# A change to a kernel

A Trainium2 kernel in raw Bass. Each change is traced through the code before it is run; then its result is given, and at the end why.

## The inputs

The reference program's inputs, by name, type and shape:

~~~text
L0_attn_x: float32 [4, 512, 128]
L0_attn_Wq: float32 [128, 128]
L0_attn_bq: float32 [128]
L0_attn_Wk: float32 [128, 128]
L0_attn_bk: float32 [128]
L0_attn_Wv: float32 [128, 128]
L0_attn_bv: float32 [128]
L0_attn_Wo: float32 [128, 128]
L0_attn_bo: float32 [128]
L0_attn_rel_key: float32 [256, 8]
L0_ffn_w_gate: int32 [384, 128]
L0_ffn_w_up: int32 [384, 128]
L0_ffn_w_down: int32 [128, 384]
L1_attn_qW: float32 [4, 32, 32]
L1_attn_qb: float32 [4, 32]
L1_attn_kW: float32 [4, 32, 32]
L1_attn_kb: float32 [4, 32]
L1_attn_vW: float32 [4, 32, 32]
L1_attn_vb: float32 [4, 32]
L1_attn_oW: float32 [4, 32, 32]
L1_attn_ob: float32 [4, 32]
L1_attn_J: float32 [128]
L1_ffn_gate_w: float32 [8, 128]
L1_ffn_w1: float32 [512, 8, 128]
L1_ffn_b1: float32 [8, 512]
L1_ffn_w2: float32 [128, 8, 512]
L1_ffn_b2: float32 [8, 128]
~~~

## The kernel

This version passes the check below. Parts that the changes do not touch are left out, as marked.

~~~python
import numpy as np
import concourse.bass as bass
from concourse import mybir
from contextlib import ExitStack
class Signal:
    def __init__(self, sem, per):
        self.sem, self.per = sem, per
    def at(self, batch, n):
        return batch * self.per + n
def build_sandwich(nc, X, Wq, bq, Wk, bk, Wv, bv, Wo, bo, rel_key, w_gate, w_up, w_down,
                   qW, qb, kW, kb, vW, vb, oW, ob, J, gate_w, w1, b1, w2, b2, out):
    f32, f32r, i32, u32 = mybir.dt.float32, mybir.dt.float32r, mybir.dt.int32, mybir.dt.uint32
    ALU = mybir.AluOpType
    ACT = mybir.ActivationFunctionType
    AXX = mybir.AxisListType.X
    B, S, E = X.shape
    P = 128
    T = S // P
    NREL, D = rel_key.shape
    H = E // D
    OCT = 2
    HO = H // OCT
    QB = 8
    QS = 2 * QB
    NST = S // QS
    SPT = P // QS
    BPT = P // QB
    RR = QB * D
    HID = w_gate.shape[0]
    FT = HID // P
    NF, NE, _ = w1.shape
    MF = NF // P
    GH = 4
    HG = H // GH
    GR = GH * D
    KC = S // P
    NCH = HG * KC * GH
    QD = E // 4
    SCALE = float(D) ** -0.5
    DEQ = 1.0 / 127.0
    LN_EPS, QN_EPS = 1e-5, 1e-6
    MASKED = -1e30
    TWO_PI = 2.0 * np.pi
    GELU_C, GELU_S = 0.044715, float(np.sqrt(2.0 / np.pi))
    NB = 4
    UP_BANKS, DOWN_BANKS = (0, 5), (6, 7)
    NUP = len(UP_BANKS)
    SLOTS = 2 * GH
    NT = (2 * S + NE * (P - 1)) // P
    ROWS = NT * P
    assert HO * D == RR == 64 and HO == QB and E == P
    AM, QV, QS_BANK, B7 = 4, 5, 6, 7
    FILLS = {"H": (2, 4, 6, 8, 10),
             "F": (0, 5, 7, 9, 11, 13, 15, 17, 19, 25, 27, 29, 31, 33, 35), "N": (0, 2, 7, 9, 14)}
    RANKED = 14
    LAST = B - 1
    BY_GELU = LAST - 1
    NX = NT + 4
    def plan(quat_first=False):
        SL = 2 * NST
        other = [[] for _ in range((B + 2) * SL)]
        def put(r, first, stage, b, n, every=1):
            if 0 <= b < B:
                for k in range(n):
                    other[r * SL + first + k * every].append((stage, b))
        for r in range(B + 2):
            a, f, q = r, r - 1, r - 2
            late = 2 if q >= 1 else 0
            put(r, 0, "Q", q - 1, 5)
            if a < B:
                put(r, 2, "R", a, 1)
                put(r, 14, "R", a, 1)
                put(r, 30, "R", a, 1)
            put(r, 0, "A", a - 1, 6)
            put(r, 6, "N", q - 1, 2)
            if a < B:
                put(r, 6 + late, "F", f, 7)
                put(r, 17 + late, "F", f, 17)
                put(r, 34 + late, "F", f, 1)
                put(r, 38 + late, "F", f, 12)
            else:
                put(r, 8, "F", f, 5)
                put(r, 16, "F", f, 20)
                put(r, 39, "F", f, 12)
            if a == 0:
                put(r, 1, "W", 0, 46)
            if a + 1 < B:
                put(r, 41, "H", a + 1, 2)
                put(r, 47, "H", a + 1, 10)
                put(r, 52, "R", a + 1, 1)
            put(r, 52, "S", f, 1)
            put(r, SL - 1, "S", f, 1)
            if q - 1 == 0:
                put(r, 52, "N", 0, 20)
            if q - 1 == 1:
                put(r, 51, "N", 1, 5)
                put(r, 59, "N", 1, 15)
                put(r, 30, "X", 0, NX, 2)
            if q - 1 == 2:
                put(r, 10, "N", 2, 5)
                put(r, 18, "N", 2, 15)
                put(r, 17, "X", 1, NX, 2)
                put(r, 33, "C", 0, 4, 3)
                put(r, 50, "C", 0, 4)
        for stage in "HHIHHIHHRHHIHHHH":
            yield (stage, 0)
        for r in range(B + 2):
            a, q = r, r - 2
            if a < B:
                yield ("A", a)
            for s in range(SL):
                now = [("A", a)] if a < B else []
                quat = [("Q", q)] if 0 <= q < B else []
                yield from quat + now if quat_first else now + quat
                yield from other[r * SL + s]
        yield from [("Q", LAST)] * 5
        for k in range(RANKED):
            yield ("N", LAST)
            if 2 <= k <= 6 or k >= RANKED - 2:
                yield ("X", LAST - 1)
        for k in range(NE):
            yield ("D", LAST)
            yield from [("X", LAST - 1)] * (3, 3, 3, 3, 0, 0, 0, 0)[k]
            yield from [("C", LAST - 2)] * (2, 2, 2, 2, 0, 0, 0, 0)[k]
            yield from [("C", LAST - 1)] * (0, 0, 0, 0, 0, 4, 2, 2)[k]
        yield ("D", LAST)
    UP_APART = 1
    def up_apart(stage, b, piece):
        return stage == "F" and b == LAST and piece in (9, 13, 17)
    TURNS = {"H": (2,), "F": (5, 25), "N": (7,)}
    fill_no, turn_no, met, scattered_by = {}, {}, {}, {}
    for stage, b in plan():
        piece = met.get((stage, b), 0)
        met[stage, b] = piece + 1
        if piece in FILLS.get(stage, ()) and not up_apart(stage, b, piece):
            fill_no[stage, b, piece] = len(fill_no)
        if piece in TURNS.get(stage, ()):
            turn_no[stage, b, piece] = len(turn_no)
            if stage == "N" and b < LAST:
                scattered_by[len(turn_no)] = b + 1
    PREP = [("gate_up", 0), ("gate_up", 1), ("down", 2), ("small", None)]
    PREP += [(kind, e) for e in range(NE) for kind in ("w1", "w2")]
    NPREP = len(PREP)
    def take(stages, quat_first=False):
        begun = {}
        for stage, b in plan(quat_first):
            if stage in stages:
                if (stage, b) not in begun:
                    begun[stage, b] = stages[stage](b)
                next(begun[stage, b], None)
    ctx = ExitStack()
    with ctx:
        nc.disable_value_cache = True
        def sb(name, shape, dt=f32):
            return ctx.enter_context(nc.sbuf_tensor(name, shape, dt))
        def sem(name):
            return ctx.enter_context(nc.semaphore(name))
        ident = sb("ident", [P, P])
        ones = sb("ones", [1, P])
        eighth_mask = sb("eighth_mask", [P, QB])
        ahead_mask = sb("ahead_mask", [P, QS])
        ahead_pick = sb("ahead_pick", [P, 2, QB, HO])
        same_part = sb("same_part", [P, P])
        signs = sb("signs", [P, 4])
# ... lines 165 to 193 left out
        steps = sb("steps", [P, S // P])
        x_all = sb("x_all", [P, B, T, E])
        stats = sb("stats", [P, T, 6])
        moments = sb("moments", [P, T, 2])
# ... lines 198 to 210 left out
        with ExitStack() as shared:
            b1_two = shared.enter_context(nc.sbuf_tensor("b1_two", [P, NE, P], f32r))
            b1_pick = shared.enter_context(nc.sbuf_tensor("b1_pick", [P, MF * P], f32r))
            b1_tile = shared.enter_context(nc.sbuf_tensor("b1_tile", [P, 4, P], f32r))
# ... lines 215 to 225 left out
        v2_two = sb("v2_two", [P, 2, T, H, D + 1])
        late = sb("late", [P, (SLOTS + 3) * S])
        head_probs = late[:, 0:SLOTS * S].rearrange("p (a s) -> p a s", a=SLOTS)
        outT2 = late[:, SLOTS * S:(SLOTS + 1) * S]
        attn2 = late[:, (SLOTS + 1) * S:(SLOTS + 2) * S].rearrange("p (t e) -> p t e", t=T)
        attnT2 = late[:, (SLOTS + 2) * S:(SLOTS + 3) * S]
        den2 = sb("den2", [P, T, GH])
        moe_h = late[:, 0:2 * MF * S].rearrange("p (a f s) -> p a f s", a=2, f=MF)
        acc = attn2
        gates_T = outT2[0:NE, :].rearrange("p (t s) -> p t s", t=T)
        y_out = attnT2.rearrange("p (t e) -> p t e", t=T)
        w1_in = late[:, 0:MF * NE * P].rearrange("p (m e d) -> p m e d", m=MF, e=NE)
        o0 = MF * NE * P
        wf_in = late[:, o0:o0 + 3 * HID].rearrange("p (w n) -> p w n", w=3)
        o0 += 3 * HID
        rel_rep = late[:, o0:o0 + 2 * P].rearrange("p (a o d i) -> p a o d i", a=NREL // P, o=OCT, d=D)
        rel_first = late[:, o0 + 2 * P:o0 + 3 * P].rearrange("p (h d) -> p h d", h=H)
        assert o0 + 3 * P == (SLOTS + 3) * S
        qbias_in = hid[0:1, 0, :].rearrange("a (m w o) -> a m w o", m=4, w=4)
        qbias_row = hid[0:1, 1, :].rearrange("a (m w o) -> a m w o", m=4, w=4)
        j_row, j_turn = hid[0:1, 2, 0:P], hid[0:1, 2, P:2 * P]
        with ExitStack() as shared:
            k_parts = shared.enter_context(nc.sbuf_tensor("k_parts", [P, HG, S], f32r))
            q_heads = shared.enter_context(nc.sbuf_tensor("q_heads", [P, 2, GH, S], f32r))
# ... lines 250 to 255 left out
        def part(n):
            taken[0] += n
            return space[:, taken[0] - n:taken[0]]
# ... lines 259 to 273 left out
        k_dram, q_dram = [[nc.dram_tensor(f"{n}_parts_{b}", [H, 4, D, S], f32, kind="Internal").ap() for b in range(B)]
                          for n in "kq"]
        q_nat_dram = [nc.dram_tensor(f"q_by_token_{b}", [T, BPT, QB, OCT * D, HO], f32, kind="Internal").ap()
                      for b in range(B)]
        x_dram = [nc.dram_tensor(f"x_by_expert_{b}", [ROWS, P], f32, kind="Internal").ap() for b in range(LAST)]
        y_dram = [nc.dram_tensor(f"y_by_expert_{b}", [ROWS, P], f32, kind="Internal").ap() for b in range(LAST)]
# ... lines 280 to 291 left out
        before, all_ones = head_T[:, 0:P], head_T[:, P:2 * P]
# ... lines 293 to 301 left out
        ps = ctx.enter_context(nc.psum_tensor("ps", [P, 8, 512], f32))
        ld_x, ld_rel = sem("ld_x"), sem("ld_rel")
        ld_attn, ld_ffn, ld_quat, ld_moe = sem("ld_attn"), sem("ld_ffn"), sem("ld_quat"), sem("ld_moe")
        ld_rows = sem("ld_rows")
# ... lines 306 to 353 left out
        k_spread = [Signal(sem(f"k_spread{hg}"), 16) for hg in range(HG)]
        q_spread = [Signal(sem(f"q_spread{hg}"), 16 * GH) for hg in range(HG)]
        s2_ready = Signal(sem("s2_ready"), NCH)
        e2_ready = Signal(sem("e2_ready"), NCH)
        av2_ps = Signal(sem("av2_ps"), HG * KC)
        outT2_ready = Signal(sem("outT2_ready"), HG)
        turned2_ps = Signal(sem("turned2_ps"), HG)
        attn2_ready = Signal(sem("attn2_ready"), HG)
        router_in = Signal(sem("router_in"), 1)
        router_exp = Signal(sem("router_exp"), 1)
        gates_ready = Signal(sem("gates_ready"), 1)
        gatesT_ps = Signal(sem("gatesT_ps"), 1)
        gatesT_ready = Signal(sem("gatesT_ready"), 1)
        accb_ps = Signal(sem("accb_ps"), 1)
        acc_ready = Signal(sem("acc_ready"), 1)
        moe_h_ps = Signal(sem("moe_h_ps"), NE * MF)
        moe_h_ready = Signal(sem("moe_h_ready"), NE * MF)
        moe_y_ps = Signal(sem("moe_y_ps"), NE)
        moe_y_used = Signal(sem("moe_y_used"), NE)
        x_final = Signal(sem("x_final"), 1)
        x_stored = Signal(sem("x_stored"), 16)
        ranked_in = Signal(sem("ranked_in"), 1)
        rows_ready = Signal(sem("rows_ready"), 1)
        tiles_ready = Signal(sem("tiles_ready"), 1)
        scattered = Signal(sem("scattered"), 16 * 2 * T)
        rows_zero = sem("rows_zero")
        rank_consts = sem("rank_consts")
        ld_b = sem("ld_b")
        b1_zero = sem("b1_zero")
        b1_ready = sem("b1_ready")
        wc_ready = Signal(sem("wc_ready"), NT)
        xg_in = [sem(f"xg_in{k}") for k in range(3)]
        xT_ps = Signal(sem("xT_ps"), NT)
        xgT_ready = Signal(sem("xgT_ready"), NT)
        up_ps = Signal(sem("up_ps"), NT)
        hb_ready = Signal(sem("hb_ready"), NT)
        hv_ready = Signal(sem("hv_ready"), NT)
        tanh_ready = Signal(sem("tanh_ready"), NT)
        hx_ready = Signal(sem("hx_ready"), NT)
        down_ps = Signal(sem("down_ps"), NT)
        yx_ready = Signal(sem("yx_ready"), NT)
        y_stored = [sem(f"y_stored{k}") for k in range(2)]
        y_gathered = [sem(f"y_gathered{b}") for b in range(LAST)]
        MATS = [qW, kW, vW, oW]
        QBIAS = [qb, kb, vb, ob]
        def quat_banks(b):
            return [QS_BANK] if b + 2 < B else [QS_BANK, 0]
        block = ctx.enter_context(nc.Block())
        @block.sync
        def _(sp):
            sp.dma_start(x_all[:, 0, :, :], X[0].rearrange("(t p) e -> p t e", p=P)).then_inc(ld_x, 16)
            sp.dma_start(rel_in[:], rel_key.rearrange("(a p) d -> p a d", p=P)).then_inc(ld_rel, 16)
            sp.dma_start(w_qkvo[:, 0, :], Wq).then_inc(ld_attn, 16)
            sp.dma_start(k_bias[:], bk.rearrange("(p a) -> p a", a=1)).then_inc(ld_attn, 16)
            for j, w in enumerate((Wk, Wv, Wo)):
                sp.dma_start(w_qkvo[:, 1 + j, :], w).then_inc(ld_attn, 16)
            sp.dma_start(q_bias[:], bq.rearrange("(p a) -> p a", a=1)).then_inc(ld_attn, 16)
            sp.dma_start(v_bias[:], bv.rearrange("(p a) -> p a", a=1)).then_inc(ld_attn, 16)
            sp.dma_start(o_bias[:], bo.rearrange("(a p) -> a p", a=1)).then_inc(ld_attn, 16)
            sp.dma_start(j_row, J.rearrange("(a p) -> a p", a=1)).then_inc(ld_rows, 16)
            for m, w in enumerate(QBIAS):
                sp.dma_start(qbias_in[:, m, :, :], w.rearrange("(a w) o -> a w o", a=1)).then_inc(ld_rows, 16)
            sp.dma_start(q_bias_rep[:], bq.rearrange("(a e) -> a e", a=1).broadcast_to([P, P])).then_inc(ld_bias, 16)
            for b in range(1, B):
                sp.dma_start(x_all[:, b, :, :], X[b].rearrange("(t p) e -> p t e", p=P)).then_inc(ld_x, 16)
            sp.dma_start(wi_in[:, 0, :].rearrange("p (f d) -> p f d", f=FT),
                         w_gate.rearrange("(f p) d -> p f d", p=P)).then_inc(ld_ffn, 16)
            sp.dma_start(wi_in[:, 1, :].rearrange("p (f d) -> p f d", f=FT),
                         w_up.rearrange("(f p) d -> p f d", p=P)).then_inc(ld_ffn, 16)
            sp.dma_start(wi_in[:, 2, :], w_down).then_inc(ld_ffn, 16)
            sp.dma_start(gate_in[:], gate_w).then_inc(ld_moe, 16)
            sp.dma_start(b1_in[:], b1).then_inc(ld_moe, 16)
            sp.dma_start(b2_sb[:], b2).then_inc(ld_moe, 16)
            def spread_k(b, hg):
                if b:
                    sp.wait_ge(s2_ready.sem, s2_ready.at(b - 1, (hg + 1) * GH * KC))
                sp.dma_start(k_parts[:, hg, :].bitcast(f32),
                             k_dram[b][hg * GH:(hg + 1) * GH].rearrange("g c d s -> (g c d) s")
                             ).then_inc(k_spread[hg].sem, 16)
            def spread_q(b, hg):
                if b * HG + hg >= 2:
                    sp.wait_ge(s2_ready.sem, s2_ready.at(b, (hg - 1) * GH * KC))
                for g in range(GH):
                    sp.dma_start(q_heads[g * GR:(g + 1) * GR, hg % 2, g, :].bitcast(f32),
                                 q_dram[b][hg * GH + g].rearrange("c d s -> (c d) s")).then_inc(q_spread[hg].sem, 16)
            def head(b):
                for _ in range(5):
                    yield
                sp.wait_ge(b7_free, fill_no["H", b, 4] + 1)
                sp.dma_start(q_nat_dram[b].rearrange("t n i e c -> (n i) t (e c)"), q_nat[:]).then_inc(q_nat_out.sem, 16)
                yield
            def relative(b):
                if b == 0:
                    sp.wait_ge(q_rel_zero, 1)
                sp.wait_ge(q_nat_out.sem, q_nat_out.at(b + 1, 0))
                for t in range(T):
                    if b * T + t >= 2:
                        sp.wait_ge(scores_ready.sem, scores_ready.at(b, SPT * (t - 1)))
                    for i in range(QB):
                        sp.dma_start(q_rel[i:P:QB, t % 2, :, i, :],
                                     q_nat_dram[b][t, :, i, :, :].rearrange("n e c -> e n c")).then_inc(q_rel_in[t % 2], 16)
                    yield
            def weights(b):
                sp.dma_start(w1_in, w1.rearrange("(m p) e d -> p m e d", p=P)).then_inc(ld_experts, 16)
                sp.dma_start(w2_in[:], w2).then_inc(ld_experts, 16)
                yield
                yield
                for m, w in enumerate(MATS):
                    for c in range(4):
                        rows = slice(c * QD, (c + 1) * QD)
                        for p0, n, by in ([(0, 4, 1)], [(0, 2, 2), (1, 2, 2)], [(0, 2, 1), (2, 2, 1)],
                                          [(i, 1, 1) for i in range(4)])[c]:
                            w0 = c ^ p0
                            sp.dma_start(w_quat[rows, m, p0:p0 + (n - 1) * by + 1:by, :],
                                         w[w0:w0 + (n - 1) * by + 1:by].rearrange("w d o -> d w o")
                                         ).then_inc(ld_quat, 16)
                for _ in range(43):
                    yield
                sp.wait_ge(heads_zero, 1)
                for b in range(LAST):
                    sp.dma_start(x_dram[b].rearrange("(p n) d -> p (n d)", p=P),
                                 q_heads[:].rearrange("p a g s -> p (a g s)")[:, 0:ROWS].bitcast(f32)
                                 ).then_inc(rows_zero, 16)
                yield
            def spread(b):
                if b == 0:
                    sp.wait_ge(rows_zero, 16 * LAST)
                sp.wait_ge(k_half_ready.sem, k_half_ready.at(b, 1))
                for c in range(4):
                    sp.dma_start(k_dram[b][:, c, :, :], k_half[:, c // 2, :].bitcast(f32)).then_inc(k_out.sem, 16)
                sp.wait_ge(q_half_ready.sem, q_half_ready.at(b, 1))
                for c in range(4):
                    sp.dma_start(q_dram[b][:, c, :, :], q_half[:, c % 2, :].bitcast(f32)).then_inc(q_out.sem, 16)
                sp.wait_ge(k_out.sem, k_out.at(b + 1, 0))
                sp.wait_ge(q_out.sem, q_out.at(b + 1, 0))
                spread_k(b, 0)
                spread_q(b, 0)
                spread_k(b, 1)
                spread_k(b, 2)
                yield
                spread_q(b, 1)
                spread_k(b, HG - 1)
                yield
            def quat(b):
                for hg in range(2, HG):
                    for _ in range(17 if hg == 2 else GH * KC):
                        yield
                    spread_q(b, hg)
                yield
            def by_expert(b):
                if b == 0:
                    sp.wait_ge(av_ps.sem, av_ps.at(B, 0))
                    for row in (0, GR):
                        sp.dma_start(b1_in2[row:row + MF], b1.rearrange("e (m f) -> m e f", m=MF)).then_inc(ld_b, 16)
                    sp.dma_start(b2_rep, b2.rearrange("(a e) d -> a e d", a=1).broadcast_to([P, NE, P])
                                 ).then_inc(ld_b, 16)
                sp.wait_ge(scattered.sem, scattered.at(b + 1, 0))
                def load(j):
                    if b * NT + j >= 3:
                        sp.wait_ge(xT_ps.sem, xT_ps.at(b, j - 2))
                    sp.dma_start(xg[:, j % 3, :], x_dram[b][j * P:(j + 1) * P, :]).then_inc(xg_in[j % 3], 16)
                for j in range(2):
                    load(j)
                for j in range(NX):
                    if j + 2 < NT:
                        load(j + 2)
                    n = j - 4
                    if n >= 0:
                        sp.wait_ge(yx_ready.sem, yx_ready.at(b, n + 1))
                        sp.dma_start(y_dram[b][n * P:(n + 1) * P, :], yx[:, (b * NT + n) % 2, :]
                                     ).then_inc(y_stored[(b * NT + n) % 2], 16)
                    yield
            def store(b):
                sp.wait_ge(x_final.sem, b + 1)
                sp.dma_start(out[b].rearrange("(t p) e -> p t e", p=P), x_all[:, b, :, :]
                             ).then_inc(x_stored.sem, 16)
            def sums(b):
                for _ in range(T + 3):
                    yield
                store(b)
                yield
            def all_experts(b):
                for _ in range(NE):
                    yield
                store(b)
                yield
            take({"H": head, "R": relative, "W": weights, "S": spread, "Q": quat, "X": by_expert, "C": sums,
                  "D": all_experts})
            sp.wait_ge(x_stored.sem, x_stored.at(B, 0))
        @block.gpsimd
        def _(pool):
            done = [0]
            def step(ins):
                done[0] += 1
                ins.then_inc(pool_step, 1)
                pool.wait_ge(pool_step, done[0])
            step(pool.memset(ident[:], 0.0))
            step(pool.affine_select(out=ident[:], in_=ident[:], compare_op=ALU.not_equal, fill=1.0,
                                    base=0, pattern=[[-1, P]], channel_multiplier=1))
            pool.memset(ones[:], 1.0).then_inc(consts_early, 1)
            step(pool.memset(eighth_mask[:], SCALE))
# ... lines 555 to 586 left out
            def relative(b):
                for t in range(T):
                    pool.wait_ge(b7_free, fill_no["H", b, 6] + 1)
                    if b * T + t >= 2:
                        pool.wait_ge(scores_ready.sem, scores_ready.at(b, SPT * (t - 1)))
                    pool.tensor_tensor(
                        out=q_wide[:, t % 2, :, :, :],
                        in0=qT[:, t * P:(t + 1) * P].rearrange("p (n i) -> p n i", i=QB)
                        .unsqueeze(3).broadcast_to([P, BPT, QB, HO]),
                        in1=eighth_mask[:].unsqueeze(1).unsqueeze(1).broadcast_to([P, BPT, QB, HO]),
                        op=ALU.mult).then_inc(qwide_ready.sem, 1)
                    yield
            def attention(b):
                if b >= 1:
                    pool.wait_ge(pT_ps.sem, pT_ps.at(b, 0))
                pool.memset(probs[:, :, 0:P], 0.0).then_inc(probs_zero.sem, 1)
                pool.memset(probs[:, :, P:S], 0.0).then_inc(probs_zero.sem, 1)
                yield
            def weights(b):
                for _ in range(45):
                    yield
                pool.wait_ge(prep_dve, NPREP // 2)
                pool.wait_ge(prep_act, (NPREP + 1) // 2)
                pool.wait_ge(toep_dma, 16 * QB)
                pool.memset(q_heads[:].bitcast(f32), 0.0).then_inc(heads_zero, 1)
# ... lines 612 to 638 left out
            def by_expert(b):
# ... lines 640 to 650 left out
                pool.wait_ge(tiles_ready.sem, tiles_ready.at(b, 1))
                for j in range(NX):
                    if j < NT:
                        if b * NT + j >= 4:
# ... lines 655 to 667 left out
            def sums(b):
                for k in range(2):
                    pool.wait_ge(y_stored[k], 16 * (((b + 1) * NT + 1 - k) // 2))
                if b >= 2:
                    pool.wait_ge(x_final.sem, b - 1)
                for t in range(T):
                    for k in range(2):
                        pool.indirect_dma_start(
                            y_got[b % 2][:, t, k, :], None, y_dram[b],
                            bass.IndirectOffsetOnAxis(ap=row_no[:, b, t, k:k + 1], axis=0)
                        ).then_inc(y_gathered[b], 16)
                    yield
            take({"R": relative, "A": attention, "W": weights, "N": norm, "X": by_expert, "C": sums})
        def turned_bank(b, n, o):
            return (QV, QS_BANK)[o] if b < 2 else 2 * (n % 2) + o
        def copy_pT(eng, copy, o, done, b, n):
            eng.wait_ge(pT_ps.sem, pT_ps.at(b, OCT * n + o + 1))
            t, c = n // SPT, n // SPT + 1
            if n % SPT == 0 and b * T + t >= 1:
                eng.wait_ge(av_ps.sem, av_ps.at(b, t))
            copy(probsT[:, o, 0:c, :, (n % SPT) * QB:(n % SPT + 1) * QB].rearrange("p c (z h) i -> p (c z) h i", z=2),
                 ps[:, turned_bank(b, n, o), 0:c * P].rearrange("p (k i h) -> p k h i", i=QB, h=HO)
                 ).then_inc(done.sem, 1)
        def prep_copy(eng, copy, n, done):
# ... lines 692 to 701 left out
            elif kind == "w1":
                last = copy(w1T[:, a, :], bank[:, :])
            else:
                last = copy(w2T[:, :, a, :], bank[:, :].rearrange("p (m d) -> p m d", m=MF))
            last.then_inc(done, 1)
        @block.scalar
        def _(act):
            def copy(o, i):
                return nc.scalar.activation(o, i, ACT.Copy)
            chain = [0]
            def step(ins):
                chain[0] += 1
                ins.then_inc(act_chain, 1)
                act.wait_ge(act_chain, chain[0])
# ... lines 716 to 720 left out
                def shift(places):
                    for i in places:
                        c = S - QB - NREL + 1 + i
                        act.dma_start(toep[i:P:QB, c:c + NREL], rel_rows[i:P:QB, :]).then_inc(toep_dma, 16)
# ... lines 725 to 734 left out
            def full(stage, b, piece):
                act.wait_ge(b7_full, fill_no[stage, b, piece] + 1)
# ... lines 737 to 764 left out
            def weights(b):
                for k in range(NPREP):
                    yield
                    if k % 2 == 0:
                        prep_copy(act, copy, k, prep_act)
                    yield
                yield
                act.wait_ge(bias_ps, 1)
                copy(qbias_col[:], bank7[:, 1:4])
                nc.scalar.mul(j_bias[:], bank7[:, 0:1], 0.1 / E).then_inc(bias_ready, 1)
                yield
            def attention(b):
                def exps(n):
                    act.wait_ge(max_ready.sem, max_ready.at(b, n + 1))
                    if n % SPT == 0:
                        act.wait_ge(probs_zero.sem, probs_zero.at(b, 1 if n == 0 else 2))
                    L = QS * (n + 1)
                    for o in range(OCT):
                        k = 2 * (n % 2) + o
                        if n >= 2:
                            act.wait_ge(pT_ps.sem, pT_ps.at(b, OCT * (n - 2) + o + 1))
                        nc.scalar.activation(probs[:, k, 0:L], ps[:, k, 0:L], ACT.Exp,
                                             bias=neg_max[:, n % 4, o:o + 1]).then_inc(exp_ready.sem, 1)
# ... lines 788 to 802 left out
            def copy_attnT(b, t):
                act.wait_ge(attnT_ps.sem, attnT_ps.at(b, t + 1))
                copy(attnT[:, t * P:(t + 1) * P].rearrange("p (n z i) -> p z n i", z=2, i=QB),
                     ps[:, AM, 0:P].rearrange("p (z n i) -> p z n i", z=2, i=QB)
                     ).then_inc(attnT_ready.sem, 1)
# ... lines 808 to 849 left out
            def quat(b):
                banks = quat_banks(b)
                for i in range(NCH):
                    act.wait_ge(s2_ready.sem, s2_ready.at(b, i + 1))
                    if b * NCH + i >= SLOTS:
                        act.wait_ge(av2_ps.sem, av2_ps.at(b, i // GH - 1))
                    nc.scalar.activation(head_probs[:, i % SLOTS, :], ps[:, banks[i % len(banks)], :], ACT.Exp,
                                         bias=j_bias[:]).then_inc(e2_ready.sem, 1)
                    yield
# ... lines 859 to 878 left out
            def by_expert(b):
                for j in range(NX):
                    if j < NT and b == BY_GELU:
                        act.wait_ge(xT_ps.sem, xT_ps.at(b, j + 1))
# ... lines 883 to 889 left out
                    if 0 <= n < NT:
                        m = b * NT + n
                        act.wait_ge(up_ps.sem, up_ps.at(b, n + 1))
                        if b == BY_GELU:
                            act.wait_ge(down_ps.sem, down_ps.at(b, n - 2))
                            nc.scalar.activation(hb[:, n % 3, :], ps[:, 1 + m % 2, :], ACT.Gelu_apprx_tanh
                                                 ).then_inc(hb_ready.sem, 1)
                        else:
                            if m >= 2:
                                act.wait_ge(hx_ready.sem, hx_ready.at(b, n - 1))
# ... lines 900 to 919 left out
        def _(dve):
            chain = [0]
            def step(ins):
                chain[0] += 1
                ins.then_inc(dve_chain, 1)
                dve.wait_ge(dve_chain, chain[0])
            def full(stage, b, piece):
                dve.wait_ge(b7_full, fill_no[stage, b, piece] + 1)
            bank7 = ps[:, B7, :]
            def copy(o, i):
                return nc.vector.tensor_copy(o, i)
# ... lines 931 to 937 left out
            def distances(b):
# ... lines 939 to 941 left out
                BIG = 1.5 * 2.0 ** 23
                c1 = 6.28125
                c2 = float(np.float32(TWO_PI - c1))
                PI_IN = float(np.nextafter(np.float32(np.pi), np.float32(0)))
# ... lines 946 to 954 left out
            def carry_wait():
                return copy(spare[:, 0:1], ident[:, 0:1])
            def spread_of(src, mv):
                for t in range(T):
                    last = nc.vector.bn_stats(stats[:, t, :], src[:, t, :])
                step(last)
                carried = carry_wait()
                for t in range(T):
                    last = nc.vector.bn_aggr(mv[:, t, :], stats[:, t, :])
                step(last)
                return carried
# ... lines 966 to 982 left out
            def spread_xn(x, no):
                if no in scattered_by:
                    dve.wait_ge(scattered.sem, scattered.at(scattered_by[no], 0))
                for t in range(T):
                    nc.vector.tensor_scalar(xn[:, t, :], x[:, t, :], moments[:, t, 0:1], rstd[:, t:t + 1],
                                            ALU.subtract, ALU.mult).then_inc(xn_ready, 1)
# ... lines 989 to 1009 left out
            def token_tiles(bank):
                return ps[:, bank, :].rearrange("p (t e) -> p t e", t=T)
            def head(b):
                dve.wait_ge(ld_x, 16 * (1 if b == 0 else B))
                spread_of(x_all[:, b, :, :], moments)
                yield
                root_of(moments, rstd[:])
                spread_xn(x_all[:, b, :, :], turn_no["H", b, 2])
                yield
                if b == 0:
# ... lines 1020 to 1032 left out
            SIGN = {0: "+---", 1: "+++-", 2: "+-++", 3: "++-+"}
            def weights(b):
                dve.wait_ge(ld_ffn, 3 * 16)
                nc.vector.tensor_scalar(wf_in, wi_in[:], DEQ, None, ALU.mult).then_inc(wf_ready, 1)
                for k in range(NPREP):
                    if k < 12:
                        w, part = k // 4 + 1, k % 4
                        src = qbias_in[:, :, 0, :] if w == 1 else qbias_row[:, :, part, :]
                        if part == 0 and w > 1:
                            dve.wait_ge(qb_ready, 4 * (w - 1))
                        nc.vector.tensor_tensor(out=qbias_row[:, :, part, :], in0=src, in1=qbias_in[:, :, w, :],
                                                op=ALU.add if SIGN[part][w] == "+" else ALU.subtract
                                                ).then_inc(qb_ready, 1)
                    elif k < 16:
                        if k == 12:
                            dve.wait_ge(ld_quat, 4 * 9 * 16)
                            dve.wait_ge(consts_ready, 1)
                        m = k - 12
                        nc.vector.tensor_tensor(out=w_quat[:, m, :, :], in0=w_quat[:, m, :, :],
                                                in1=signs[:].unsqueeze(2).broadcast_to([P, 4, QD]),
                                                op=ALU.mult).then_inc(signs_done, 1)
                    elif k == 16:
                        step(nc.vector.memset(xnT[:], 0.0))
                        step(nc.vector.memset(xnT[0:1, 0:P], 1.0))
                        step(nc.vector.memset(xnT[GR:GR + 1, 0:P], 1.0))
                        step(copy(bias_pick[:], xnT[:, 0:P]))
                        copy(bias_hl[:], xnT[:, P:3 * P].rearrange("p (a e) -> p a e", a=2)
                             ).then_inc(pick_ready, 1)
                        dve.wait_ge(pick_ready, 1)
                    yield
                    if k % 2:
                        prep_copy(dve, copy, k, prep_dve)
                    yield
                for _ in range(3):
                    yield
                dve.wait_ge(bias_ps, 2)
                both = bank7[:, 0:2 * P].rearrange("p (a e) -> p a e", a=2)
                step(copy(bias_hl[0:2 * GR, :, :], both[0:2 * GR, :, :]))
                nc.vector.tensor_tensor(out=bias_hl[GR:2 * GR, :, :], in0=both[GR:2 * GR, :, :],
                                        in1=bias_hl[GR:2 * GR, :, :].bitcast(f32), op=ALU.subtract
                                        ).then_inc(pick_ready, 1)
                yield
            def copy_outT(b, t):
                dve.wait_ge(av_ps.sem, av_ps.at(b, t + 1))
                copy(outT[:], ps[:, AM, :]).then_inc(outT_ready.sem, 1)
            def divide(bank, dst, slots):
                o = ps[:, bank, :].rearrange("p (k g r) -> p k g r", k=4, g=GH)
                step(nc.vector.reciprocal(slots, o[:, :, :, D]))
                return nc.vector.tensor_tensor(out=dst, in0=o[:, :, :, 0:D],
                                               in1=slots.unsqueeze(3).broadcast_to([P, 4, GH, D]), op=ALU.mult)
            def divide_tile(b, t):
                dve.wait_ge(turned_ps.sem, turned_ps.at(b, t + 1))
                divide(AM, attn[:].rearrange("p (k g d) -> p k g d", g=GH, d=D),
                       den[:].rearrange("p (k g) -> p k g", g=GH)).then_inc(attn_ready.sem, 1)
            def attention(b):
                def maxima(n):
                    dve.wait_ge(scores_ready.sem, scores_ready.at(b, n + 1))
                    if b * NST + n >= 4:
                        dve.wait_ge(exp_ready.sem, exp_ready.at(b, OCT * (n - 3)))
                    k = 2 * (n % 2)
                    nc.vector.tensor_reduce(neg_max[:, n % 4, :], ps[:, k:k + OCT, 0:QS * (n + 1)],
                                            axis=AXX, op=ALU.max, negate=True).then_inc(max_ready.sem, 1)
# ... lines 1095 to 1111 left out
            def ffn(b):
                x = x_all[:, b, :, :]
                yield
                full("F", b, 0)
                yield from add_normed(x, token_tiles(B7), turn_no["F", b, 5], True)
                yield
                yield
                for f in range(FT):
# ... lines 1120 to 1125 left out
                    if b < LAST:
                        full("F", b, 9 + 4 * f)
                        nc.vector.scalar_tensor_tensor(out=hid[:, f, :], in0=hid[:, f, :], scalar=0.5,
                                                       in1=bank7, op0=ALU.mult, op1=ALU.mult).then_inc(b7_free, 1)
                    else:
                        dve.wait_ge(b7_free, fill_no["F", b, 7 + 4 * f] + 1)
                        dve.wait_ge(up_apart_ps, f + 1)
# ... lines 1133 to 1139 left out
                yield from add_normed(x, token_tiles(B7), turn_no["F", b, 25], True)
# ... lines 1141 to 1155 left out
            def quat(b):
                for hg in range(HG):
                    for _ in range(18 if hg == 0 else 14):
                        yield
                    dve.wait_ge(av2_ps.sem, av2_ps.at(b, KC * (hg + 1)))
# ... lines 1161 to 1168 left out
            def norm(b):
                x = x_all[:, b, :, :]
                for _ in range(3):
                    yield
                full("N", b, 2)
                yield from add_normed(x, token_tiles(B7), turn_no["N", b, 7], True)
# ... lines 1175 to 1178 left out
                def per_token(a):
                    return a.broadcast_to([P, T, NE])
# ... lines 1181 to 1205 left out
                if b == LAST:
# ... lines 1207 to 1213 left out
                    return
                nc.vector.tensor_scalar(top_p[:, b, :, :], top8[:, :, 0:2], 1.0 if b == BY_GELU else 0.5, None,
                                        ALU.mult)
                nc.vector.tensor_tensor(out=both[:, 0:T, :], in0=gates[:], in1=gates2[:], op=ALU.add
# ... lines 1218 to 1245 left out
            def by_expert(b):
                if b == 0:
# ... lines 1248 to 1252 left out
                    nc.vector.tensor_tensor(out=b1_two[GR:GR + MF], in0=b1_in2[GR:GR + MF],
                                            in1=b1_two[GR:GR + MF].bitcast(f32), op=ALU.subtract
                                            ).then_inc(b1_ready, 1)
                for j in range(NX):
                    if j < NT and b != BY_GELU:
                        dve.wait_ge(xT_ps.sem, xT_ps.at(b, j + 1))
# ... lines 1259 to 1269 left out
                    if 0 <= n < NT:
# ... lines 1271 to 1273 left out
                        nc.vector.scalar_tensor_tensor(out=yx[:, (b * NT + n) % 2, :], in0=wc[:, (b * NT + n) % 4, W2:W3],
                                                       scalar=1.0 if b == BY_GELU else 2.0,
                                                       in1=ps[:, AM, 0:P], op0=ALU.mult, op1=ALU.add
                                                       ).then_inc(yx_ready.sem, 1)
# ... lines 1278 to 1285 left out
            def finish(x, y, part_y):
                spread_of(y, moments)
                yield
                root_of(moments, rstd[:])
                for t in range(T):
                    last = nc.vector.tensor_scalar(part_y[:, t, :], y[:, t, :], moments[:, t, 0:1],
                                                   rstd[:, t:t + 1], ALU.subtract, ALU.mult)
                step(last)
                nc.vector.tensor_tensor(out=x, in0=x, in1=part_y, op=ALU.add).then_inc(x_final.sem, 1)
            def sums(b):
# ... lines 1296 to 1308 left out
                yield
                yield from finish(x_all[:, b, :, :], acc_x, y_x)
                yield
            def all_experts(b):
# ... lines 1313 to 1315 left out
                for e in range(NE):
# ... lines 1317 to 1323 left out
                    dve.wait_ge(moe_y_used.sem, e + 1)
                for _ in finish(x_all[:, b, :, :], acc, y_out):
                    pass
                yield
# ... lines 1328 to 1330 left out
        def _(pe):
# ... lines 1332 to 1335 left out
            def fill(stage, b, piece):
                if fill_no[stage, b, piece]:
                    pe.wait_ge(b7_free, fill_no[stage, b, piece])
            def turn(bank, no):
                for t in range(T):
                    pe.wait_ge(xn_ready, T * no + t + 1)
                    last = nc.tensor.transpose(ps[:, bank, t * P:(t + 1) * P], xn[:, t, :], ident[:])
                return last
            def project(bank, w, which, src):
                mm(ps[:, bank, :], bias_pick[:], bias_hl[:, which, :].unsqueeze(1).broadcast_to([P, T, P]),
                   start=True, stop=False, skip_group_check=True)
                for t in range(T):
                    last = mm(ps[:, bank, t * P:(t + 1) * P], src[:, t * P:(t + 1) * P], w,
                              start=False, stop=True, skip_group_check=True)
                return last
# ... lines 1351 to 1388 left out
            def weights(b):
                pe.wait_ge(wf_ready, 1)
                pe.wait_ge(b7_free, fill_no["H", b, 10] + 1)
                for k, (kind, a) in enumerate(PREP):
                    if kind == "small":
                        pe.wait_ge(ld_moe, 3 * 16)
                    if (kind, a) == ("w1", 0):
                        pe.wait_ge(ld_experts, 2 * 16)
                    if k:
                        pe.wait_ge((prep_dve, prep_act)[k % 2], (k + 1) // 2)
                    bank = bank7
                    if kind in ("gate_up", "down"):
                        for f in range(FT):
                            last = nc.tensor.transpose(bank[:, f * P:(f + 1) * P],
                                                       wf_in[:, a, f * P:(f + 1) * P], ident[:])
                    elif kind == "small":
                        nc.tensor.transpose(bank[:, 0:NE], gate_in[:], ident[0:NE, 0:NE])
                        for m in range(MF):
                            last = nc.tensor.transpose(bank[:, NE * (m + 1):NE * (m + 2)],
                                                       b1_in[:, m * P:(m + 1) * P], ident[0:NE, 0:NE])
                    elif kind == "w1":
                        for m in range(MF):
                            last = nc.tensor.transpose(bank[:, m * P:(m + 1) * P], w1_in[:, m, a, :], ident[:])
                    else:
                        for m in range(MF):
                            last = nc.tensor.transpose(bank[:, m * P:(m + 1) * P],
                                                       w2_in[:, a, m * P:(m + 1) * P], ident[:])
                    last.then_inc(prep_ps, 1)
                    yield
                    yield
                pe.wait_ge(prep_act, NPREP // 2)
                pe.wait_ge(prep_dve, NPREP // 2)
                pe.wait_ge(j_ready, 2)
                pe.wait_ge(qb_ready, 12)
                for m in range(3):
                    mm(bank7[:, 1 + m:2 + m], row[:, m, :], ones[:, 0:1], start=True, stop=True)
                mm(bank7[:, 0:1], ones[:], j_sum[:], start=True, stop=True).then_inc(bias_ps, 1)
                yield
                yield
                pe.wait_ge(bias_ready, 1)
                pe.wait_ge(signs_done, 4)
                mm(bank7[:, 0:P], v_bias[:].broadcast_to([P, P]), w_qkvo[:, 3, :], start=True, stop=False)
                mm(bank7[:, 0:P], ones[:], o_bias[:], start=False, stop=True)
                mm(bank7[:, P:2 * P], qbias_col[:, 2:3].broadcast_to([P, P]), wq2[:, 3, :], start=True, stop=False)
                mm(bank7[:, P:2 * P], ones[:], row[:, 3, :], start=False, stop=True).then_inc(bias_ps, 1)
                yield
            octets = [(slice(o * RR, (o + 1) * RR), o) for o in range(OCT)]
            tiles = [(rows, o, z) for z in range(2) for rows, o in octets]
            def scores(b, n):
# ... lines 1438 to 1444 left out
                L = QS * (n + 1)
# ... lines 1446 to 1492 left out
            def turn_out(bank, src):
                for k in range(4):
                    last = nc.tensor.transpose(ps[:, bank, k * P:(k + 1) * P], src[:, k * P:(k + 1) * P], ident[:])
                return last
            def attention(b):
                def turn_tile(t):
                    pe.wait_ge(outT_ready.sem, outT_ready.at(b, t + 1))
                    turn_out(AM, outT).then_inc(turned_ps.sem, 1)
                def attn_T(t):
                    pe.wait_ge(attn_ready.sem, attn_ready.at(b, t + 1))
                    nc.tensor.transpose(ps[:, AM, 0:P], attn[:], ident[:]).then_inc(attnT_ps.sem, 1)
# ... lines 1504 to 1533 left out
            def ffn(b):
# ... lines 1535 to 1547 left out
                for f in range(FT):
# ... lines 1549 to 1552 left out
                    if b < LAST:
                        fill("F", b, 9 + 4 * f)
                        mm(bank7, wuT[:, f * P:(f + 1) * P], xnT[:], start=True, stop=True).then_inc(b7_full, 1)
                    else:
                        if f:
                            pe.wait_ge(up_apart_used, f)
# ... lines 1559 to 1593 left out
            def quat(b):
                banks = quat_banks(b)
                R = len(banks)
# ... lines 1597 to 1618 left out
            def values(b, j):
                hg, kc = j // KC, j % KC
                pe.wait_ge(e2_ready.sem, e2_ready.at(b, GH * (j + 1)))
                if kc == 0 and b + hg:
                    pe.wait_ge(attn2_ready.sem, attn2_ready.at(b, hg))
                for g in range(GH):
                    last = mm(ps[32 * g:32 * g + D + 1, QV, :], v2_two[:, b % 2, kc, hg * GH + g, :],
                              head_probs[:, (GH * j + g) % SLOTS, :], start=(kc == 0), stop=(kc == KC - 1))
                last.then_inc(av2_ps.sem, 1)
# ... lines 1628 to 1662 left out
            def by_expert(b):
                for j in range(NX):
                    if j < NT:
                        pe.wait_ge(xg_in[j % 3], 16 * (b * (NT // 3) + j // 3 + 1))
# ... lines 1667 to 1670 left out
                    if 0 <= n < NT:
# ... lines 1672 to 1674 left out
                        if m >= 2:
                            if b == BY_GELU and n >= 2:
                                pe.wait_ge(hb_ready.sem, hb_ready.at(b, n - 1))
                            else:
                                pe.wait_ge(hx_ready.sem, hx_ready.at(b, n - 1))
                        mm(ps[:, 1 + m % 2, :], b1_tile[:, m % 4, :], b1_pick[:],
# ... lines 1681 to 1686 left out
                    if 0 <= n < NT:
                        if b == BY_GELU:
                            pe.wait_ge(hb_ready.sem, hb_ready.at(b, n + 1))
                        else:
                            pe.wait_ge(hx_ready.sem, hx_ready.at(b, n + 1))
                        if b * NT + n:
# ... lines 1693 to 1699 left out
                def up(e):
                    for m in range(MF):
                        n = e * MF + m
                        if n >= NUP:
                            pe.wait_ge(moe_h_ready.sem, n - NUP + 1)
                        mm(ps[:, UP_BANKS[n % NUP], :], w1T[:, e, m * P:(m + 1) * P], xnT[:], start=True, stop=True
                           ).then_inc(moe_h_ps.sem, 1)
                def down(e):
                    pe.wait_ge(moe_h_ready.sem, (e + 1) * MF)
                    if e == 1:
                        pe.wait_ge(acc_ready.sem, 1)
                    if e >= 2:
                        pe.wait_ge(moe_y_used.sem, e - 1)
                    for t in range(T):
                        for m in range(MF):
                            last = mm(ps[:, DOWN_BANKS[e % 2], t * P:(t + 1) * P],
                                      moe_h[:, e % 2, m, t * P:(t + 1) * P], w2T[:, m, e, :],
                                      start=(m == 0), stop=(m == MF - 1))
                    last.then_inc(moe_y_ps.sem, 1)
# ... lines 1719 to 1739 left out
_INS = ['L0_attn_x', 'L0_attn_Wq', 'L0_attn_bq', 'L0_attn_Wk', 'L0_attn_bk', 'L0_attn_Wv', 'L0_attn_bv',
# ... lines 1741 to 1743 left out
def kernel(**inputs):
# ... lines 1745 to 1750 left out
    for name in _INS:
        a = _np.ascontiguousarray(inputs[name])
        arrays[f"in_{name}_dram"] = a
        args.append(nc.dram_tensor(f"in_{name}_dram", a.shape, _mybir.dt.from_np(a.dtype), kind="ExternalInput").ap())
    shape = _np.shape(inputs['L0_attn_x'])
    o = nc.dram_tensor("out_dram", shape, _mybir.dt.float32, kind="ExternalOutput").ap()
# ... lines 1757 to 1760 left out
~~~

## The check

Each version is built for the chip and then run in the instruction-level simulator with its race detector on. The run must end, and the outputs must be finite and agree with the reference within bounds. A version can fail by a data race, a semaphore race, a deadlock, NaN or inf, wrong values, a read of memory that it has not written, or a refusal by the build. The simulator fills memory that was never written with NaN and refuses most reads of bytes that still belong to an earlier tile.

## Change 1, to the kernel above

~~~diff
--- before.py
+++ after.py
@@ -74,31 +74,33 @@
             put(r, 0, "A", a - 1, 6)
             put(r, 6, "N", q - 1, 2)
             if a < B:
-                put(r, 6 + late, "F", f, 7)
+                put(r, 6 + late, "F", f, 5)
+                put(r, 14 + late, "F", f, 2)
                 put(r, 17 + late, "F", f, 17)
                 put(r, 34 + late, "F", f, 1)
                 put(r, 38 + late, "F", f, 12)
             else:
                 put(r, 8, "F", f, 5)
-                put(r, 16, "F", f, 20)
-                put(r, 39, "F", f, 12)
+                put(r, 19, "F", f, 20)
+                put(r, 41, "F", f, 12)
             if a == 0:
                 put(r, 1, "W", 0, 46)
             if a + 1 < B:
                 put(r, 41, "H", a + 1, 2)
                 put(r, 47, "H", a + 1, 10)
                 put(r, 52, "R", a + 1, 1)
-            put(r, 52, "S", f, 1)
-            put(r, SL - 1, "S", f, 1)
+            for slot in (52, 55, 58, SL - 1) if a < B else (53, 56, 59, SL - 1):
+                put(r, slot, "S", f, 1)
             if q - 1 == 0:
                 put(r, 52, "N", 0, 20)
             if q - 1 == 1:
                 put(r, 51, "N", 1, 5)
                 put(r, 59, "N", 1, 15)
-                put(r, 30, "X", 0, NX, 2)
+                put(r, 33, "X", 0, NX, 2)
             if q - 1 == 2:
                 put(r, 10, "N", 2, 5)
-                put(r, 18, "N", 2, 15)
+                put(r, 21, "N", 2, 9)
+                put(r, 32, "N", 2, 6)
                 put(r, 17, "X", 1, NX, 2)
                 put(r, 33, "C", 0, 4, 3)
                 put(r, 50, "C", 0, 4)
@@ -414,8 +416,6 @@
             for m, w in enumerate(QBIAS):
                 sp.dma_start(qbias_in[:, m, :, :], w.rearrange("(a w) o -> a w o", a=1)).then_inc(ld_rows, 16)
             sp.dma_start(q_bias_rep[:], bq.rearrange("(a e) -> a e", a=1).broadcast_to([P, P])).then_inc(ld_bias, 16)
-            for b in range(1, B):
-                sp.dma_start(x_all[:, b, :, :], X[b].rearrange("(t p) e -> p t e", p=P)).then_inc(ld_x, 16)
             sp.dma_start(wi_in[:, 0, :].rearrange("p (f d) -> p f d", f=FT),
                          w_gate.rearrange("(f p) d -> p f d", p=P)).then_inc(ld_ffn, 16)
             sp.dma_start(wi_in[:, 1, :].rearrange("p (f d) -> p f d", f=FT),
@@ -456,6 +456,8 @@
             def weights(b):
                 sp.dma_start(w1_in, w1.rearrange("(m p) e d -> p m e d", p=P)).then_inc(ld_experts, 16)
                 sp.dma_start(w2_in[:], w2).then_inc(ld_experts, 16)
+                for b in range(1, B):
+                    sp.dma_start(x_all[:, b, :, :], X[b].rearrange("(t p) e -> p t e", p=P)).then_inc(ld_x, 16)
                 yield
                 yield
                 for m, w in enumerate(MATS):
@@ -484,10 +486,12 @@
                 sp.wait_ge(q_half_ready.sem, q_half_ready.at(b, 1))
                 for c in range(4):
                     sp.dma_start(q_dram[b][:, c, :, :], q_half[:, c % 2, :].bitcast(f32)).then_inc(q_out.sem, 16)
+                yield
                 sp.wait_ge(k_out.sem, k_out.at(b + 1, 0))
                 sp.wait_ge(q_out.sem, q_out.at(b + 1, 0))
                 spread_k(b, 0)
                 spread_q(b, 0)
+                yield
                 spread_k(b, 1)
                 spread_k(b, 2)
                 yield
~~~

### Trace

1. Hunks, in order.
 - `plan`, a < B: F pieces 5 and 6 move from `6 + late` to `14 + late`. This touches B7 and `xn` timing.
 - `plan`, a >= B: F's 20 pieces go 16 → 19, and its last 12 go 39 → 41.
 - S: 2 pieces become 4, at 52/55/58/63 or 53/56/59/63.
 - X 0 start goes 30 → 33. N 2's 15 pieces at 18 become 9 at 21 and 6 at 32.
 - The `x_all` loads for b >= 1 (`ld_x`) move into sp `weights`.
 - sp `spread` gets two more yields (`k_out`, `q_out`, `k_spread`, `q_spread`).

2. Constants. E = P = 128, QB = 8 and RR = 64 give D = 8 and H = 16. A bank row of 512 against `head_probs[:, i, :]` gives S = 512 and T = 4. QS = 16, NST = 32, SL = 64, NT = 2040 // 128 = 15, NX = 19. X is placed for 0 and 1 and the tail runs X of LAST-1, so LAST = 3 and B = 4. BY_GELU = 2. Round r=4 has a=4 (not < B), f=3, q=2, and q-1=1.

3. Piece counts. F at a < B: 5+2+17+1+12 = 37, as 7+17+1+12 = 37 before. At r=4: 5+20+12 = 37. S: `spread` has four yields and four slots. N 2: 2+5+9+6 = 22, same as N 0. Nothing is dropped.

4. `x_all` loads. Does a reader get ahead? `head(b)` on DVE waits `ld_x, 16 * (1 if b == 0 else B)`, so b >= 1 waits for 64. The loads are issued at r=0 slot 1 and H 1 starts at slot 41. Before `weights`, sp passes head(0)'s wait on `b7_free` for H 0's fill 4, which follows DVE's wait of 16. The 16 can now be met by the first load only. Closed.

5. sp `spread`. Piece 1 waits for `k_out` and `q_out` at b+1 before any read of `k_dram` or `q_dram`, so the extra yield does not unguard them. `spread_k(b, 1)` and `spread_k(b, 2)` at slot 58 wait for s2 at 32 and 48 of the former batch, in the past by then. The last piece stays at slot 63. At r=4 S starts at 53, after F's last slot 52. No forward wait appears.

6. F pieces 5 and 6 at 14 + late: for r=3 that is 16 and 17, then 19 onward. No H or N piece falls between, so the order of `turn_no` and `moments` holds. N 0's turn is followed by F 3's turn 5 at r=4 slot 19, after N 0 ends at slot 7.

7. N 2 against C 0 at r=5. N 2 pieces 16..21 lie at 32..37 and C 0 pieces 0..3 at 33, 36, 39, 42. Does `moments` clash? `finish` has its own pieces after the accumulation, probably in the group at 50..53. The scratch lines of `norm` and `sums` are left out, so no fault can be shown here.

8. X 0 at r=4: slots 33, 35, ..., 63, then r=5 slots 1, 3, 5. X 1 starts at 17 of r=5. F pieces 9, 13, 17 (up_apart) lie at 23, 27, 31 against 20, 24, 28 before. X moved by the same 3, so the distance stays.

9. F 3's last pieces at r=4: piece 25 at 41, 27 at 43, ..., 35 at 51, 36 at 52. N 1 is untouched: `put(r, 51, "N", 1, 5)`, so N 1 piece 2 is at 51 and piece 3 at 52. Before, F ended at 50 and the two did not overlap. Pieces 35 of F and 2 of N are both B7 fills, now in one slot. F is put first, so fill_no of N 1's 2 is one above that of F 3's 35.

10. What does PE do at slot 51? It runs quat 51, then F 35 (fills bank 7), then N 2, whose `fill` runs `pe.wait_ge(b7_free, fill_no[stage, b, piece])`. That wait needs every earlier fill released, F 35 included. Who releases F 35, and when? The printed consumers lag by one piece: DVE `ffn` yields once and then does `full("F", b, 0)`, and DVE `norm` yields three times and then does `full("N", b, 2)`. The consumer of fill 35 is left out. F has a piece 36 with no fill in it, whose evident use is that release, at slot 52.

11. Can the consumer reach slot 52 while PE stands at N 2 in slot 51? Order in `other` at slot 51 is F 35, N 1 piece 2, X 0 piece (51 - 33) / 2 = 9.
 - DVE: `by_expert` at j = 9, b = 0 != BY_GELU, runs `dve.wait_ge(xT_ps.sem, xT_ps.at(b, j + 1))`, which is 10. PE's transpose for j = 9 is in its X piece 9, behind the blocked N fill. DVE therefore never gets to slot 52.
 - ACT: at slot 52 `quat` first waits `s2_ready.at(b, 53)`. sp's `quat` waits for s2 16 at piece 17, which fits PE making chunk i in piece i, so chunk 52 is PE's slot 52, again behind the fill. ACT's X piece 9 at slot 51 also waits `up_ps`, likely given by PE in the same piece.
 Either owner of F 36 is held by PE, and PE is held by F 36.

12. Did a similar overlap exist before? At r=2, F 33 is at 46 with its consumer at 47, and H 2's fill is at 47. F 35 at 48 waits for H 3 at 48. H 4 at 49 waits for F 36 at 49. Each release lies in the same slot as the waiting fill, never in the next one. At r=3, F 36 is at 51 and N 0's fill 2 at 52. At the old r=4, F 36 was at 50, N 2 at 51, and X on even slots. The next-slot dependence is new, and the X shift to odd slots places X 9 right behind it.

13. Weighing. Steps 4 to 6 and 8 close, and step 7 stays unseen. The cycle of steps 9 to 11 holds on every schedule if fill 35 is released in piece 36, since each queue follows `plan`. The piece in which the release occurs is unseen. The forecast is a hang in round 4 at slot 51: PE waits for `b7_free`, while DVE waits for `xT_ps` and ACT waits for `s2_ready` or `up_ps`.

Verdict before the run: it deadlocks (chance of passing: 24 in 100).

### Result

The version deadlocked.

~~~text
DeadlockException: Deadlock detected!
simulate(): machine quiescent with 24 timeline(s) still parked — deadlock:
  Core 0: PE waits for ACT, ACT waits for PE.
  Core 0: PE is stuck at I-12858 (Matmult, kernel.py:1349): b7_free (Sem132) is 82 and must be >= 83. ACT I-4716 (Activation, kernel.py:714) would add 1, but comes 4 instructions after I-4710, where ACT is stuck; 13 more instructions would add to it.
  Core 0: ACT is stuck at I-4710 (EventSemaphore, just before kernel.py:904): up_ps (Sem201) is 8 and must be >= 9. PE I-12873 (Matmult, kernel.py:1687) would add 1, but comes 12 instructions after I-12858, where PE is stuck; 36 more instructions would add to it.
  Core 0: DVE is stuck at I-6876 (TensorCopy, kernel.py:934): xT_ps (Sem199) is 9 and must be >= 10. PE I-12865 (Matmult, kernel.py:1673) would add 1, but comes 6 instructions after I-12858, where PE is stuck; 35 more instructions wou
~~~

## Trying a fix

Steps 9 to 11 found this. PE's I-12858 is N 1's fill, wanting `b7_free` 83. ACT's I-4716 gives it, four instructions behind I-4710, whose `up_ps` 9 comes from PE's later X piece. DVE wants `xT_ps` 10. `put(r, 41, "F", f, 12)` sets it off.

~~~diff
--- before.py
+++ after.py
@@ -83,5 +83,5 @@
                 put(r, 8, "F", f, 5)
                 put(r, 19, "F", f, 20)
-                put(r, 41, "F", f, 12)
+                put(r, 40, "F", f, 12)
             if a == 0:
                 put(r, 1, "W", 0, 46)
~~~

F 3's pieces 25 to 36 now take slots 40 to 51, still after piece 24 at 38. Fill 35 is at 50, and piece 36 stands before N 1's fill and X 0's piece 9 in slot 51, so the release needs nothing from PE behind that fill. Piece counts, fill order and S at 53 are unchanged. The remaining risk is a left-out wait or shared scratch in the moved X, N 2 or C pieces, which the deadlock could have hidden. Chance of passing: 82 in 100.

The patched version passed the check.

The run confirms the slot order; no chip ran it. The patch cures the fault, giving up one of the two slots by which F 3's last twelve pieces moved. Starting N 1's group at 52 would likely serve too (not run). The forecast's "moved X, N 2 or C pieces" is wrong on C: no hunk moves it. That piece 36 releases fill 35 rests on left-out lines. No kept hunk was tested alone.

## Why change 1 failed

The deciding rule comes from code and message: each engine runs its stream in `plan` order, and a wait holds all that stands behind it. A release must therefore not be listed behind a piece that waits on work PE issues only after the fill in need of it. Before the change F 3's piece 36 lay in slot 50, ahead of N 1's fill in 51, and that gap protected the lines.

A chip would hang too; the Trainium skill's hang guide names unsatisfiable semaphore waits as a usual cause.

The trace in hindsight. The forecast of a deadlock was right. Steps 9 to 11 decided it, and they hold. The release of F 35 in piece 36 was a guess on left-out `ffn` lines; the message shows ACT owning the missing release, behind its `up_ps` wait, which settles the open owner. Step 11's `up_ps` remark was also a guess and holds. Its `s2_ready` branch was never reached. The clash of `moments` in step 7 stays on left-out lines; the patched version keeps the slots of N 2 and C 0 and passed.

To carry over. When pieces of a static multi-engine schedule are moved, list for each shared bank the slot of every fill and of the release before it. Then check that no engine must pass a wait on work queued behind the next fill in order to reach that release.
